# A change to a kernel

A Trainium2 kernel in raw Bass. Each change is traced through the code before it is run; then its result is given, and at the end why.

## The inputs

From the reference program:

~~~python
kernel_name = 'mk_pixart_resid_d1_seqx_r4_b9a11b'
~~~

The reference program's inputs, by name, type and shape:

~~~text
x: float32 [16, 256, 256]
ctx_1024: float32 [16, 120, 256]
condB_pt: float32 [16]
_lenS2: int32 [16]
L0_xcond_W_a: float32 [256, 256]
L0_xcond_W_c: float32 [256, 512]
L0_ffn_w12: float32 [8, 1024, 256]
L0_ffn_w3: float32 [8, 256, 512]
L0_ffn_gate_w: float32 [8, 256]
~~~

## The kernel

This version passes the check below. Parts that the changes do not touch are left out, as marked.

~~~python
import concourse.bass as bass
from concourse import mybir
from contextlib import ExitStack
F32 = mybir.dt.float32
F32R = mybir.dt.float32r
BF16 = mybir.dt.bfloat16
I32 = mybir.dt.int32
ACT = mybir.ActivationFunctionType
ALU = mybir.AluOpType
AX = mybir.AxisListType
ds = bass.ds
P = 128
NB = 16
QT = 2
D = 256
DC = D // P
L = 120
NE = 8
FH = 512
FC = FH // P
TOK = NB * QT * P
WINDOW, DEV_POW, MASKED, EPS = 16.0, 128.0, 1.0e9, 1.0e-5
META = D
IDCOL = META + NE
ROW = 272
CAP = TOK + P
XS_ROWS = NE * CAP + P
NBLK = 2 * TOK // P + NE - 1
TABW = 3
RT = 2 * QT
WE = DC * 2 * FH + FC * D
PC = 1024
EARLY = 6
LATE = NE - EARLY
WCH = 2 * PC
CHUNKS = EARLY * WE // WCH
LATEP = LATE * WE // PC
POOLP = 4
WALL = 2 * NE * WE
LATE0 = 2 * EARLY * WE
W2OFF = 2 * DC * 2 * FH
BIG = 3.0e38
CREDIT = 4
U = 4
PEEL = 8
def done(n):
    return CREDIT + 1 + n
def freed(n, ring):
    return CREDIT + 1 + n - ring
def landed(n, u):
    return (n - u) * (16 // U) + 16
def settle(engine, sem):
    engine.sem_inc(sem, 1)
def link(engine, instruction, sem, value):
    instruction.then_inc(sem, 1)
    engine.wait_ge(sem, value)
def build(nc, x_d, ctx_d, cond_d, len_d, wa_d, wc_d, w_d, gate_d, out_d):
    xs = nc.dram_tensor("expert_rows", [XS_ROWS, ROW], F32, kind="Internal").ap()
    x_v = x_d.rearrange("(b j p) d -> p b j d", j=QT, p=P)
    out_v = out_d[0:TOK, :].rearrange("(b j p) d -> p b j d", j=QT, p=P)
    with ExitStack() as ctx:
        def sem(name):
            return ctx.enter_context(nc.semaphore(name))
        def place(stack):
            return lambda name, shape, dt=F32: stack.enter_context(nc.sbuf_tensor(name, shape, dt))
        sb = place(ctx)
        ident = sb("ident", [P, P])
        tail = sb("tail", [P, ROW])
        tab = sb("tab", [1, NBLK, TABW], I32)
        tailrow = sb("tailrow", [1, NE], I32)
        with ExitStack() as two:
            sb = place(two)
            wall = sb("wall", [P, WALL], F32R)
            xb = sb("xb", [P, U, ROW])
            meta = sb("meta", [P, U, NE + 1])
            xt2 = sb("xt2", [P, 2, 2, DC, P], F32R)
            sil = sb("sil", [P, FH])
# ... lines 78 to 80 left out
        late = wall[:, LATE0:WALL].rearrange("p (q h c) -> p q h c", h=2, c=PC)
        late_raw = late[:, :, 1, :].bitcast(F32)
        with ExitStack() as one:
            sb = place(one)
            sb("early_parts", [P, LATE0])
            room = nc.sbuf_base + 2 * LATE * WE * 4
            xt = sb("x", [P, U, QT, D])
            h = sb("h", [P, 2, QT, D])
            hT = sb("hT", [P, 2, QT, DC, P])
            th = sb("th", [P, QT, D])
            wst = sb("wst", [P, WCH])
            cx = sb("cx", [P, U, DC, L])
            wa = sb("wa", [P, DC, D])
# ... lines 94 to 107 left out
            lidx = sb("lidx", [P, L])
            keep = sb("keep", [P, L])
            bias = sb("bias", [P, L])
            assert nc.sbuf_base <= room
        with ExitStack() as one:
            sb = place(one)
            sb("all_parts", [P, WALL])
            h2T = sb("h2T", [P, QT, DC, P])
            xrow = sb("xrow", [P, U * QT, ROW])
# ... lines 117 to 127 left out
            mv = sb("mv", [P, U, 4, 2])
            ve = sb("ve", [P, 4])
            rstd = sb("rstd", [P, U, 4])
            nmr = sb("nmr", [P, QT])
            mhalf = sb("mhalf", [P, 4])
            sc = sb("sc", [P, RT, NE])
            m12 = sb("m12", [P, 2, RT])
# ... lines 135 to 160 left out
        def bank(name, shape, stack):
            return stack.enter_context(nc.psum_tensor(name, shape, F32))
# ... lines 163 to 181 left out
        s_mat = sem("s_mat")
        s_x = [sem(f"s_xin{i}") for i in range(U)]
        s_cx = [sem(f"s_cx{i}") for i in range(U)]
        s_w = sem("s_w")
        s_res = [sem(f"s_res{i}") for i in range(U)]
        s_fill = sem("s_fill")
        s_scat = sem("s_scat")
        s_rows = sem("s_rows")
        s_late = sem("s_late")
        s_xb = [sem(f"s_xb{i}") for i in range(U)]
        s_add = sem("s_add")
        s_settle_pool = sem("s_settle_pool")
# ... lines 194 to 201 left out
        s_ve = sem("s_ve")
        s_rstd = sem("s_rstd")
        s_h = sem("s_h")
        s_hTp = sem("s_hTp")
        s_hT = sem("s_hT")
# ... lines 207 to 209 left out
        s_kn = sem("s_kn")
        s_vg = sem("s_vg")
        s_s = sem("s_s")
        s_t = sem("s_t")
        s_ex = sem("s_ex")
        s_ri = sem("s_ri")
        s_en = sem("s_en")
        s_eTp = sem("s_eTp")
        s_eT = sem("s_eT")
        s_o = sem("s_o")
        s_th = sem("s_th")
        s_x2 = sem("s_x2")
        s_nmr = sem("s_nmr")
        s_h2 = sem("s_h2")
        s_h2Tp = sem("s_h2Tp")
        s_h2T = sem("s_h2T")
        s_g = sem("s_g")
        s_sc = sem("s_sc")
        s_dm = sem("s_dm")
        s_e2 = sem("s_e2")
        s_occ = sem("s_occ")
        s_p = sem("s_p")
        s_pe = sem("s_pe")
        s_idx = sem("s_idx")
        s_acc = sem("s_acc")
        s_r = sem("s_r")
        s_q = sem("s_q")
        s_whi = sem("s_whi")
        s_wlo = sem("s_wlo")
# ... lines 239 to 241 left out
        s_tab = sem("s_tab")
        s_late_hi = sem("s_late_hi")
        s_late_lo = sem("s_late_lo")
        s_xtp = sem("s_xtp")
        s_meta = sem("s_meta")
        s_xhi = sem("s_xhi")
        s_xlo = sem("s_xlo")
        s_h1 = sem("s_h1")
        s_hh = sem("s_hh")
        s_sil = sem("s_sil")
        s_hid = sem("s_hid")
        s_htp = sem("s_htp")
        s_hhi = sem("s_hhi")
        s_hlo = sem("s_hlo")
        s_y = sem("s_y")
        s_yb = sem("s_yb")
        R_OPS, Q_OPS = 11, 6
        block = ctx.enter_context(nc.Block())
        def start(engine, *sems):
            for s in sems:
                engine.sem_inc(s, CREDIT)
        STEPS1 = NB + 6
        def here(n):
            return not isinstance(n, int) or 0 <= n < NB
        def pair(s, u):
            return u % 2 == 1 and here(s - 5)
        def numbered(s, u):
            return u % 2 == 0 and here(s - 6)
        def chunk(s, u):
            return u % 2 == 0 and (not isinstance(s, int) or s < 2 * CHUNKS)
        def phase1(engine, step):
            for s in range(PEEL):
                step(s, s % U)
            with engine.Fori(PEEL, NB - U + 1, U) as g:
                for u in range(U):
                    step(g + u, u)
            for s in range(NB, STEPS1):
                step(s, s % U)
        STEPS2 = NBLK + 2
        def exists(n):
            return not isinstance(n, int) or 0 <= n < NBLK
        def phase2(engine, step, peel):
            end = peel + (NBLK - peel) // U * U
            for i in range(peel):
                step(i, i % U)
            with engine.Fori(peel, end - U + 1, U) as g:
                for u in range(U):
                    step(g + u, (peel + u) % U)
            for i in range(end, STEPS2):
                step(i, i % U)
        def entry(b, column):
            return tab[0:1, ds(b, 1), column:column + 1].rearrange("a b c -> a (b c)")
        @block.sync
        def _(sp):
            sp.dma_start(cond[:, :], cond_d.rearrange("(a n) -> a n", a=1).to_broadcast([P, NB])).then_inc(s_pos, 16)
            sp.dma_start(leni[:, :], len_d.rearrange("(a n) -> a n", a=1).to_broadcast([P, NB])).then_inc(s_pos, 16)
            def load(b, u):
                if not isinstance(b, int) or b >= U:
                    sp.wait_ge(s_res[u], 4 * (b - u))
                    sp.wait_ge(s_h2, freed(b, U))
                    sp.wait_ge(s_v, freed(b, U))
                sp.dma_start(xt[:, u, :, :], x_v[:, ds(b, 1), :, :].rearrange("p b j d -> p (b j) d")).then_inc(s_x[u], 16)
                sp.dma_start(cx[:, u, :, :], ctx_d[:, ds(b, 1), :, :].rearrange("p b c l -> p (b c) l")).then_inc(s_cx[u], 16)
            def load_chunk(s):
                if not isinstance(s, int) or s >= 2:
                    sp.wait_ge(s_wlo, done(s - 1))
                sp.dma_start(wst[:, :], w_d[:, ds(s * PC, WCH)]).then_inc(s_w, 16)
            def store(b, u):
                sp.wait_ge(s_x2, done(b))
                sp.dma_start(out_v[:, ds(b, 1), :, :].rearrange("p b j d -> p (b j) d"), xt[:, u, :, :]).then_inc(s_res[u], 16)
            load(0, 0)
            sp.dma_start(wc[:, :, :], wc_d).then_inc(s_mat, 16)
            sp.dma_start(wa[:, :, :], wa_d).then_inc(s_mat, 16)
            load_chunk(0)
            sp.dma_start(gw[:, :, :], gate_d).then_inc(s_mat, 16)
            for b in range(1, U):
                load(b, b)
                if b % 2 == 0:
                    load_chunk(b)
            with sp.Fori(U, NB - U + 1, U) as g:
                for u in range(U):
                    if u % 2 == 0:
                        load_chunk(g + u)
                    store(g + (u - U), u)
                    load(g + u, u)
            load_chunk(NB)
            for b in range(NB - U, NB):
                store(b, b % U)
            for u in range(U):
                sp.wait_ge(s_res[u], 16 * (NB // U))
            sp.wait_ge(s_h2, done(NB - 1))
            sp.wait_ge(s_wlo, done(2 * CHUNKS - 1))
            sp.dma_start(late_raw, w_d[:, EARLY * WE:NE * WE].rearrange("p (q c) -> p q c", c=PC)).then_inc(s_late, 16)
            sp.dma_start(xs[NE * CAP:NE * CAP + P, :], tail[:, :]).then_inc(s_fill, 16)
            sp.dma_start(out_d[TOK:TOK + P, :], tail[:, 0:D]).then_inc(s_fill, 16)
            sp.wait_ge(s_tailrow, 1)
            for e in range(NE):
                r = sp.value_load(tailrow[0:1, e:e + 1], min_val=e * CAP, max_val=e * CAP + TOK)
                sp.dma_start(xs[ds(r, P), :], tail[:, :]).then_inc(s_fill, 16)
            sp.wait_ge(s_tab, 1)
            sp.wait_ge(s_scat, 64 * NB)
            sp.wait_ge(s_fill, 16 * (NE + 2))
            def load_block(b, u):
                r = sp.value_load(entry(b, 0), min_val=0, max_val=NE * CAP)
                sp.wait_ge(s_xtp, freed(b, U))
                sp.wait_ge(s_meta, freed(b, U))
                sp.dma_start(xb[:, u, :], xs[ds(r, P), :]).then_inc(s_xb[u], 16)
            for b in range(U):
                load_block(b, b)
# ... lines 351 to 357 left out
        def _(pool):
            start(pool, s_x2, s_rstd, s_rows)
            n = 0
            def made(instruction):
                nonlocal n
                n += 1
                link(pool, instruction, s_iota, n)
# ... lines 365 to 372 left out
            def rest():
                made(pool.memset(ones[:, :], 1.0))
                pool.affine_select(out=tri[:, :], in_=ones[:, :], compare_op=ALU.is_gt, fill=0.0,
                                   base=0, pattern=[[1, P]], channel_multiplier=-1)
                pool.iota(tokid[:, :], pattern=[[P, NB * QT]], base=0, channel_multiplier=1)
                pool.iota(ecap[:, :], pattern=[[CAP, NE]], base=0, channel_multiplier=0, **exact)
                pool.iota(rank8[:, :], pattern=[[-1, NE]], base=NE, channel_multiplier=0, **exact)
                pool.iota(j128[:, :], pattern=[[P, TOK // P]], base=0, channel_multiplier=0, **exact)
                pool.iota(biota[:, :], pattern=[[1, NBLK]], base=0, channel_multiplier=0, **exact)
                pool.memset(one8[:, :], 1.0)
                pool.memset(acc[:, :], 0.0)
                pool.memset(xrow[:, :, META:ROW], 0.0)
                made(pool.memset(tail[:, :], 0.0))
                pool.iota(tail[:, IDCOL:IDCOL + 1].bitcast(I32), pattern=[[0, 1]], base=TOK,
                          channel_multiplier=1).then_inc(s_cst, 1)
            def step(s, u):
                o, uo = s - 2, (u - 2) % U
                h_ = s - 3
                c, uc = s - 6, (u - 6) % U
                def scatter(k, j):
                    tile = uc % 2 * QT + j
                    pool.indirect_dma_start(
                        xs, bass.IndirectOffsetOnAxis(ap=idx[:, uc // 2, k, tile:tile + 1], axis=0),
                        xrow[:, uc * QT + j, :], None).then_inc(s_scat, 16)
                lo, hi = (0 if here(s) else 2), (4 if here(h_) else 2)
                if lo < hi:
                    pool.wait_ge(s_ve, done(s))
                    pool.tensor_tensor(rstd[:, u, lo:hi], ve[:, lo:hi], mhalf[:, lo:hi], ALU.pow).then_inc(s_rstd, 1)
                if isinstance(s, int) and s == 0:
                    rest()
                if here(c):
                    if not isinstance(c, int) or c > 0:
                        pool.wait_ge(s_scat, 64 * c)
                    pool.sem_inc(s_rows, 1)
                    pool.wait_ge(s_idx, done(c))
                    settle(pool, s_settle_pool)
                    scatter(0, 0)
                    scatter(1, 0)
                if here(o):
                    pool.wait_ge(s_th, done(o))
                    pool.tensor_tensor(xt[:, uo, :, :], xt[:, uo, :, :], th[:, :, :], ALU.add).then_inc(s_x2, 1)
                if here(c):
                    scatter(0, 1)
                    scatter(1, 1)
            phase1(pool, step)
            for q in range(POOLP, LATEP):
                pool.wait_ge(s_late_hi, q + 1)
                pool.tensor_tensor(late[:, q, 1, :], late_raw[:, q, :], late[:, q, 0, :].bitcast(F32),
                                   ALU.subtract).then_inc(s_late_lo, 1)
            def step2(i, u):
                k, uk = i - 2, (u - 2) % U
                if exists(k):
                    pool.wait_ge(s_yb, done(k))
                    if not isinstance(k, int) or k > 0:
                        pool.wait_ge(s_add, 16 * k)
                    settle(pool, s_settle_pool)
                    pool.indirect_dma_start(out_d, bass.IndirectOffsetOnAxis(ap=meta[:, uk, NE:NE + 1].bitcast(I32), axis=0),
                                            yb[:, uk % 2, :], None, compute_op=ALU.add).then_inc(s_add, 16)
            pool.wait_ge(s_fill, 16 * (NE + 2))
            for u in range(U):
                pool.wait_ge(s_res[u], 16 * (NB // U))
            phase2(pool, step2, 3)
        @block.scalar
        def _(act):
            start(act, s_vg, s_eT, s_hT, s_h2T, s_e2, s_whi, s_th, s_ex, s_h2, s_xhi, s_hhi, s_sil, s_yb)
            act.wait_ge(s_gdev, 2)
            act.activation(gauss[:, :], gdev[:, :], ACT.Exp, scale=-1.0 / DEV_POW).then_inc(s_gauss, 1)
            act.wait_ge(s_gauss, 1)
            def step(s, u):
                a, ua = s - 1, (u - 1) % U
                o, uo = s - 2, (u - 2) % U
                h_, uh = s - 3, (u - 3) % U
                if here(a):
                    act.wait_ge(s_hTp, done(a))
                    act.wait_ge(s_o, freed(a, 2))
                    act.activation(hT[:, ua % 2, :, :, :], psHT[:, :, :, :], ACT.Copy).then_inc(s_hT, 1)
                if here(o):
                    act.wait_ge(s_eTp, done(o))
                    act.wait_ge(s_o, freed(o, 1))
                    act.activation(eT[:, :, :], psSE[0:L, 2:4, :], ACT.Copy).then_inc(s_eT, 1)
                if chunk(s, u):
                    act.wait_ge(s_w, 8 * s + 16)
                    act.activation(wall[:, ds(s * 2 * PC, 2 * WCH)].rearrange("p (q h c) -> p q h c", h=2, c=PC)[:, :, 0, :],
                                   wst[:, :].rearrange("p (q c) -> p q c", c=PC), ACT.Copy).then_inc(s_whi, 2)
                if here(a):
                    act.wait_ge(s_t, done(a))
                    act.wait_ge(s_en, freed(a, 1))
                    for j in range(QT):
                        e = act.activation(ex[:, j, :], tS[:, j, :], ACT.Exp, bias=tmin[:, j:j + 1], scale=-1.0,
                                           accum_out=rsum[:, j:j + 1])
                    e.then_inc(s_ex, 1)
                if here(h_):
                    act.wait_ge(s_nmr, done(h_))
                    act.wait_ge(s_rows, freed(h_, U - 1))
                    for j in range(QT):
                        norm = act.activation(xrow[:, uh * QT + j, 0:D], xt[:, uh, j, :], ACT.Identity,
                                              bias=nmr[:, j:j + 1], scale=rstd[:, u, 2 + j:3 + j])
                    norm.then_inc(s_h2, 1)
                if here(o):
                    act.wait_ge(s_o, done(o))
                    act.wait_ge(s_x2, freed(o, 1))
                    act.activation(th[:, :, :], psO[:, :, :], ACT.Tanh).then_inc(s_th, 1)
                if pair(s, u):
                    act.wait_ge(s_dm, done(s - 4))
                    act.activation(e2[:, :], dm[:, :], ACT.Exp).then_inc(s_e2, 2)
                if here(s):
                    act.wait_ge(s_v, done(s))
                    act.wait_ge(s_o, freed(s, 2))
                    act.activation(vg[:, u % 2, :], psV[0:L, 0:D], ACT.Copy,
                                   scale=gauss[:, ds(s, 1)]).then_inc(s_vg, 1)
                if here(h_):
                    act.wait_ge(s_h2Tp, done(h_))
                    act.wait_ge(s_g, freed(h_, 1))
                    act.activation(h2T[:, :, :, :], psH2T[:, :, :, :], ACT.Copy).then_inc(s_h2T, 1)
            phase1(act, step)
            act.wait_ge(s_late, 16)
            for q in range(LATEP):
                act.activation(late[:, q, 0, :], late_raw[:, q, :], ACT.Copy).then_inc(s_late_hi, 1)
            def step2(i, u):
                j, k, uk = i - 1, i - 2, (u - 2) % U
                if exists(i):
                    act.wait_ge(s_xtp, done(i))
                    act.wait_ge(s_hh, freed(i, 2))
                    act.activation(xt2[:, u % 2, 0, :, :], psX[:, 0:DC, :], ACT.Copy).then_inc(s_xhi, 1)
                if exists(k):
                    act.wait_ge(s_htp, done(k))
                    act.wait_ge(s_y, freed(k, 1))
                    act.activation(ht2[:, 0, :, :], psHH[:, :, :], ACT.Copy).then_inc(s_hhi, 1)
                if exists(j):
                    act.wait_ge(s_h1, done(j))
                    act.wait_ge(s_hid, freed(j, 1))
                    act.activation(sil[:, :], psH1[:, :], ACT.Silu).then_inc(s_sil, 1)
                if exists(k):
                    e = act.value_load(entry(k, 1), min_val=0, max_val=NE - 1)
                    act.wait_ge(s_y, done(k))
                    if not isinstance(k, int) or k > 1:
                        act.wait_ge(s_add, 16 * (k - 1))
                    act.activation(yb[:, uk % 2, :], psY[:, uk % 2, 0:D], ACT.Copy,
                                   scale=meta[:, uk, ds(e, 1)]).then_inc(s_yb, 1)
            phase2(act, step2, 4)
        @block.vector
        def _(dve):
            start(dve, s_kn, s_ve, s_h, s_t, s_en, s_nmr, s_occ, s_pe, s_idx, s_acc, s_sc, s_dm, s_wlo,
                  s_meta, s_xlo, s_hid, s_hlo)
            dve.wait_ge(s_pos, 32)
            dve.wait_ge(s_cst, 2)
# ... lines 519 to 522 left out
            link(dve, dve.tensor_scalar(gdev[:, :], cond[0:L, :], pcol[0:L, 0:1], None, ALU.subtract), s_gdev, 1)
            dve.tensor_tensor(gdev[:, :], gdev[:, :], gdev[:, :], ALU.mult).then_inc(s_gdev, 1)
            d8 = rank8[:, :].unsqueeze(1).to_broadcast([P, RT, NE])
            def wide(v):
                return v.unsqueeze(2).to_broadcast([P, RT, NE])
            def step(s, u):
# ... lines 529 to 531 left out
                def r_after(n):
                    dve.wait_ge(s_r, R_OPS * (s - 5) + 2 * n)
                def q_after(n, r0):
                    dve.wait_ge(s_q, Q_OPS * r0 + 2 * n)
                if here(h_):
                    dve.wait_ge(s_x2, done(h_))
                    dve.bn_stats(bst[:, 2, :], xt[:, uh, 0, :]).then_inc(s_st2, 1)
                if here(h_):
                    dve.bn_stats(bst[:, 3, :], xt[:, uh, 1, :]).then_inc(s_st2, 1)
                if here(s):
                    dve.wait_ge(s_x[u], landed(s, u))
                    dve.bn_stats(bst[:, 0, :], xt[:, u, 0, :]).then_inc(s_st1, 1)
                    dve.bn_stats(bst[:, 1, :], xt[:, u, 1, :]).then_inc(s_st1, 1)
                if here(h_):
# ... lines 546 to 571 left out
                if lo < hi:
                    if here(h_):
                        dve.wait_ge(s_st2, 4 * h_ + 4)
                    if here(s):
                        dve.wait_ge(s_st1, 4 * s + 4)
                    dve.wait_ge(s_rstd, done(s - 1))
                    dve.tensor_scalar(ve[:, lo:hi], mv[:, u, lo:hi, 1:2].rearrange("p a b -> p (a b)"),
                                      EPS, None, ALU.add).then_inc(s_ve, 1)
                if route:
                    r_after(1)
                    dve.tensor_tensor(rt[:, :, :], sc[:, :, :], wide(m12[:, 0, :]), ALU.is_equal).then_inc(s_r, 2)
                if here(s):
                    dve.tensor_scalar(keep[:, :], lidx[:, :], first[:, ds(s, 1)], -1.0,
                                      ALU.is_ge, ALU.mult).then_inc(s_ms, 1)
                if route:
                    r_after(2)
                    dve.tensor_tensor(rk[:, :, :], rt[:, :, :], d8, ALU.mult).then_inc(s_r, 2)
                if numbered(s, u):
                    q_after(6, s - 6)
                    dve.wait_ge(s_rows, done(s - 8))
                    with nc.allow_low_precision(reason="sums of whole numbers below 2**24 are exact"):
                        dve.tensor_reduce(idx[:, (u - 6) % U // 2, :, :], q8[:, :, :, :], AX.X, ALU.add).then_inc(s_idx, 2)
                    q_after(5, s - 6)
                    dve.tensor_tensor(acc[:, :], acc[:, :], occs[:, :], ALU.add).then_inc(s_acc, 2)
                if here(s):
                    dve.wait_ge(s_ms, 3 * s + 1)
                    dve.scalar_tensor_tensor(out=keep[:, :], in0=lidx[:, :], scalar=last[:, ds(s, 1)], in1=keep[:, :],
                                             op0=ALU.is_le, op1=ALU.mult).then_inc(s_ms, 1)
                if route:
                    r_after(3)
                    dve.tensor_reduce(k12[:, 0, :], rk[:, :, :], AX.X, ALU.max).then_inc(s_r, 2)
                if here(h_):
                    dve.wait_ge(s_rstd, done(s))
                    dve.wait_ge(s_h2, freed(h_, 1))
                    dve.scalar_tensor_tensor(out=nmr[:, :], in0=mv[:, u, 2:4, 0:1].rearrange("p a b -> p (a b)"),
                                             scalar=-1.0, in1=rstd[:, u, 2:4], op0=ALU.mult, op1=ALU.mult).then_inc(s_nmr, 1)
                if route:
                    r_after(4)
                    dve.tensor_tensor(oh[:, 0, :, :], d8, wide(k12[:, 0, :]), ALU.is_equal).then_inc(s_r, 2)
                if here(a):
# ... lines 612 to 614 left out
                    for j in range(QT):
                        t = dve.tensor_tensor_reduce(out=tS[:, j, :], in0=psSE[:, j, 0:L], in1=bias[:, :],
                                                     scale=1.0, scalar=BIG, op0=ALU.add, op1=ALU.min,
                                                     accum_out=tmin[:, j:j + 1])
                    t.then_inc(s_t, 1)
                if route:
                    r_after(5)
                    dve.scalar_tensor_tensor(out=rt[:, :, :], in0=oh[:, 0, :, :], scalar=-BIG, in1=sc[:, :, :],
                                             op0=ALU.mult, op1=ALU.add).then_inc(s_r, 2)
                if here(s):
                    dve.wait_ge(s_rstd, done(s))
                    dve.wait_ge(s_hTp, freed(s, 2))
                    dve.tensor_scalar(h[:, u % 2, 0, :], xt[:, u, 0, :], mv[:, u, 0, 0:1], rstd[:, u, 0:1],
                                      ALU.subtract, ALU.mult)
                if route:
                    r_after(6)
                    dve.tensor_reduce(m12[:, 1, :], rt[:, :, :], AX.X, ALU.max).then_inc(s_r, 2)
                if here(s):
                    dve.tensor_scalar(h[:, u % 2, 1, :], xt[:, u, 1, :], mv[:, u, 1, 0:1], rstd[:, u, 1:2],
                                      ALU.subtract, ALU.mult).then_inc(s_h, 1)
                if route:
                    r_after(7)
                    dve.wait_ge(s_e2, done(s - 6))
                    dve.tensor_tensor(dm[:, :], m12[:, 1, :], m12[:, 0, :], ALU.subtract).then_inc(s_dm, 2)
                    dve.tensor_tensor(rk[:, :, :], rt[:, :, :], wide(m12[:, 1, :]), ALU.is_equal).then_inc(s_r, 2)
                if here(a):
                    dve.wait_ge(s_ex, done(a))
                    dve.reciprocal(rinv[:, :], rsum[:, :]).then_inc(s_ri, 1)
                if route:
                    r_after(8)
                    dve.tensor_tensor(rt[:, :, :], rk[:, :, :], d8, ALU.mult).then_inc(s_r, 2)
                if here(a):
                    dve.wait_ge(s_ri, a + 1)
                    dve.wait_ge(s_eTp, freed(a, 1))
                    dve.tensor_tensor(en[:, :, :], ex[:, :, :], rinv[:, :].unsqueeze(2).to_broadcast([P, QT, L]),
                                      ALU.mult).then_inc(s_en, 1)
                if route:
                    r_after(9)
                    dve.tensor_reduce(k12[:, 1, :], rt[:, :, :], AX.X, ALU.max).then_inc(s_r, 2)
                if here(s):
                    dve.wait_ge(s_ms, 3 * s + 2)
                    dve.wait_ge(s_k, done(s))
                    dve.wait_ge(s_s, freed(s, 1))
                    dve.tensor_tensor(kn[:, :, :], psK[:, :, 0:L],
                                      keep[:, :].unsqueeze(1).to_broadcast([P, DC, L]), ALU.mult).then_inc(s_kn, 1)
                if route:
                    r_after(10)
                    dve.tensor_tensor(oh[:, 1, :, :], d8, wide(k12[:, 1, :]), ALU.is_equal).then_inc(s_r, 2)
                if here(s):
                    dve.tensor_scalar(bias[:, :], keep[:, :], MASKED, MASKED, ALU.mult, ALU.add).then_inc(s_ms, 1)
                if chunk(s, u):
                    dve.wait_ge(s_whi, done(s + 1))
                    parts = wall[:, ds(s * 2 * PC, 2 * WCH)].rearrange("p (q h c) -> p q h c", h=2, c=PC)
                    dve.tensor_tensor(parts[:, :, 1, :], wst[:, :].rearrange("p (q c) -> p q c", c=PC),
                                      parts[:, :, 0, :].bitcast(F32), ALU.subtract).then_inc(s_wlo, 2)
                if route:
                    r_after(11)
                    dve.tensor_tensor(occ[:, :, :], oh[:, 0, :, :], oh[:, 1, :, :], ALU.add).then_inc(s_occ, 2)
                    dve.wait_ge(s_e2, done(s - 4))
                    dve.tensor_scalar(den[:, :], e2[:, :], 1.0, None, ALU.add).then_inc(s_q, 2)
                    dve.tensor_tensor(rt[:, :, :], oh[:, 1, :, :], wide(e2[:, :]), ALU.mult).then_inc(s_q, 2)
                    q_after(1, s - 5)
                    dve.reciprocal(p1[:, :], den[:, :]).then_inc(s_q, 2)
                    q_after(2, s - 5)
                    dve.tensor_tensor(rk[:, :, :], rt[:, :, :], oh[:, 0, :, :], ALU.add).then_inc(s_q, 2)
                    dve.wait_ge(s_occ, done(s - 4))
                    dve.tensor_reduce(occs[:, :], occ[:, :, :].rearrange("p j e -> p e j"), AX.X, ALU.add).then_inc(s_q, 2)
                    dve.tensor_copy(xrow[:, (u - 5) % U * QT:(u - 5) % U * QT + RT, IDCOL:IDCOL + 1].bitcast(I32),
# ... lines 683 to 688 left out
            def t(instruction):
                nonlocal q
                q += 1
                link(dve, instruction, s_tc, q)
# ... lines 693 to 695 left out
            NJ = TOK // P
# ... lines 697 to 707 left out
            def column(c):
                return tab[:, :, c:c + 1].rearrange("a b c -> a (b c)")
# ... lines 710 to 712 left out
            dve.tensor_copy(column(1), eb[:, :])
            dve.tensor_scalar(column(2), eb[:, :], float(2 * WE), None, ALU.mult)
            dve.tensor_scalar(column(0), rowb[:, :], float(NE * CAP), None, ALU.min).then_inc(s_tab, 1)
            for q in range(POOLP):
                dve.wait_ge(s_late_hi, q + 1)
                dve.tensor_tensor(late[:, q, 1, :], late_raw[:, q, :], late[:, q, 0, :].bitcast(F32),
                                  ALU.subtract).then_inc(s_late_lo, 1)
            def step2(i, u):
                j, k = i - 1, i - 2
                if exists(i):
                    dve.wait_ge(s_xb[u], landed(i, u))
                    if not isinstance(i, int) or i >= U:
                        dve.wait_ge(s_add, 16 * (i - U + 1))
                    dve.tensor_copy(meta[:, u, :], xb[:, u, META:IDCOL + 1]).then_inc(s_meta, 1)
                    dve.wait_ge(s_xhi, done(i))
                    dve.tensor_tensor(xt2[:, u % 2, 1, :, :], psX[:, 0:DC, :], xt2[:, u % 2, 0, :, :].bitcast(F32),
                                      ALU.subtract).then_inc(s_xlo, 1)
                if exists(k):
                    dve.wait_ge(s_hhi, done(k))
                    dve.tensor_tensor(ht2[:, 1, :, :], psHH[:, :, :], ht2[:, 0, :, :].bitcast(F32),
                                      ALU.subtract).then_inc(s_hlo, 1)
                if exists(j):
                    dve.wait_ge(s_sil, done(j))
                    dve.wait_ge(s_hh, done(j))
                    dve.wait_ge(s_htp, freed(j, 1))
                    dve.tensor_tensor(hid[:, :], sil[:, :], psH2[:, :], ALU.mult).then_inc(s_hid, 1)
            phase2(dve, step2, 4)
        @block.tensor
        def _(pe):
            start(pe, s_k, s_v, s_eTp, s_hTp, s_h2Tp, s_o, s_p, s_s, s_g, s_xtp, s_htp, s_h1, s_hh, s_y)
            pe.wait_ge(s_mat, 48)
            pe.wait_ge(s_cst, 3)
            pe.wait_ge(s_gauss, 1)
            def step(s, u):
# ... lines 747 to 750 left out
                def old_rows(j):
                    for c in range(DC):
                        pe.matmul(psO[:, j, :], hT[:, uo % 2, j, c, :], wc[:, DC + c, :], start=c == 0, stop=False)
# ... lines 754 to 801 left out
                if here(s):
                    pe.wait_ge(s_cx[u], landed(s, u))
                    pe.wait_ge(s_kn, freed(s, 1))
                    for m in range(DC):
                        for c in range(DC):
                            mm = pe.matmul(psK[:, m, 0:L], wa[:, c, m * P:(m + 1) * P], cx[:, u, c, :],
                                           start=c == 0, stop=c == DC - 1)
                    mm.then_inc(s_k, 1)
                    pe.wait_ge(s_vg, freed(s, 1))
                    for c in range(DC):
                        mm = pe.matmul(psV[0:L, 0:D], cx[:, u, c, :], wc[:, c, :], start=c == 0, stop=c == DC - 1)
                    mm.then_inc(s_v, 1)
                if here(h_):
                    pe.wait_ge(s_h2, done(h_))
                    pe.wait_ge(s_h2T, freed(h_, 1))
                    for j in range(QT):
                        for c in range(DC):
                            mm = pe.transpose(psH2T[:, j, c, :], xrow[:, uh * QT + j, c * P:(c + 1) * P], ident[:, :])
                    mm.then_inc(s_h2Tp, 1)
            phase1(pe, step)
            pe.wait_ge(s_acc, done(NB - 1))
            pe.matmul(total, ones[:, :], acc[:, :], start=True, stop=True).then_inc(s_tot, 1)
            pe.wait_ge(s_tab, 1)
            at_w12, at_w3, at_next = (pe.alloc_register(n) for n in ("at_w12", "at_w3", "at_next"))
            pe.reg_mov(at_w12, 0)
            pe.reg_mov(at_w3, 0)
            pe.reg_mov(at_next, 0)
            pe.wait_ge(s_late_lo, LATEP)
            def step2(i, u):
                j, uj = i - 1, (u - 1) % U
                k, uk = i - 2, (u - 2) % U
                limit = dict(min_val=0, max_val=2 * (NE - 1) * WE)
                if exists(i):
                    pe.wait_ge(s_xb[u], landed(i, u))
                    pe.wait_ge(s_xlo, freed(i, 1))
                    for c in range(DC):
                        mm = pe.transpose(psX[:, c, :], xb[:, u, c * P:(c + 1) * P], ident[:, :])
                    mm.then_inc(s_xtp, 1)
                if exists(k):
                    pe.wait_ge(s_hid, done(k))
                    pe.wait_ge(s_hlo, freed(k, 1))
                    for c in range(FC):
                        mm = pe.transpose(psHH[:, c, :], hid[:, c * P:(c + 1) * P], ident[:, :])
                    mm.then_inc(s_htp, 1)
                if exists(j):
                    w = pe.snap(at_w12, **limit)
                    pe.wait_ge(s_xlo, done(j))
                    for half, (dst, free, out) in enumerate(((psH1, s_sil, s_h1), (psH2, s_hid, s_hh))):
                        pe.wait_ge(free, freed(j, 1))
                        n = 0
                        for xpart, wpart in ((0, 0), (0, 1), (1, 0)):
                            for c in range(DC):
                                mm = pe.matmul(dst[:, :], xt2[:, uj % 2, xpart, c, :],
                                               wall[:, ds(w + ((2 * c + wpart) * PC + half * FH), FH)],
                                               start=n == 0, stop=n == 3 * DC - 1)
                                n += 1
                        mm.then_inc(out, 1)
                if exists(i):
                    pe.reg_load(at_next, entry(i, 2))
                if exists(k):
                    w = pe.snap(at_w3, **limit)
                    pe.wait_ge(s_yb, freed(k, 2))
                    pe.wait_ge(s_hhi, done(k))
                    n = 0
                    for hpart, wpart in ((0, 0), (0, 1), (1, 0)):
                        if hpart == 1:
                            pe.wait_ge(s_hlo, done(k))
                        for c in range(FC):
                            mm = pe.matmul(psY[:, uk % 2, 0:D], ht2[:, hpart, c, :],
                                           wall[:, ds(w + (W2OFF + wpart * PC + c * D), D)],
                                           start=n == 0, stop=n == 3 * FC - 1)
                            n += 1
                    mm.then_inc(s_y, 1)
                pe.reg_mov(at_w3, at_w12)
                pe.reg_mov(at_w12, at_next)
            phase2(pe, step2, 2)
def kernel(x, ctx_1024, condB_pt, _lenS2, L0_xcond_W_a, L0_xcond_W_c, L0_ffn_w12, L0_ffn_w3, L0_ffn_gate_w):
# ... lines 879 to 881 left out
    def chunks(a):
        return a.reshape(-1, P, a.shape[-1]).transpose(1, 0, 2)
    x, cx, wa, wc = (np.asarray(v) for v in (x, ctx_1024, L0_xcond_W_a, L0_xcond_W_c))
# ... lines 885 to 899 left out
    args = [nc.dram_tensor(k, v.shape, mybir.dt.from_np(v.dtype), kind="ExternalInput").ap() for k, v in arrays.items()]
    out = nc.dram_tensor("out_rows", (TOK + P, D), F32, kind="ExternalOutput").ap()
# ... lines 902 to 905 left out
~~~

## The check

Each version is built for the chip and then run in the instruction-level simulator with its race detector on. The run must end, and the outputs must be finite and agree with the reference within bounds. A version can fail by a data race, a semaphore race, a deadlock, NaN or inf, wrong values, a read of memory that it has not written, or a refusal by the build. The simulator fills memory that was never written with NaN and refuses most reads of bytes that still belong to an earlier tile. The race detector takes semaphore waits and drains, with what follows from them, as order. Queue order serves between TensorE's matmuls and transposes, except in the row-tile case below; on another engine it does not order a compute instruction's write after an earlier compute instruction's read, whatever the distance. It also counts as data races, when nothing orders them, two engines on one PSUM bank and 32-partition quadrant, reads included; two matmuls from different row tiles of one tiling mode into one bank and quadrant; and two Pool instructions in which different Q7 cores both read or both write the same 16 partitions, the cores being counted from each operand's start partition. A wait on an engine's compute instruction covers its earlier compute instructions. Most reads of SBUF or PSUM bytes last written under another tensor's name are refused, padding included.

## Change 1, to the kernel above

~~~diff
--- before.py
+++ after.py
@@ -35,7 +35,7 @@
 WCH = 2 * PC
 CHUNKS = EARLY * WE // WCH
 LATEP = LATE * WE // PC
-POOLP = 4
+POOLP = 2
 WALL = 2 * NE * WE
 LATE0 = 2 * EARLY * WE
 W2OFF = 2 * DC * 2 * FH
@@ -68,6 +68,7 @@
         tail = sb("tail", [P, ROW])
         tab = sb("tab", [1, NBLK, TABW], I32)
         tailrow = sb("tailrow", [1, NE], I32)
+        unused = sb("unused", [P, 1])
         with ExitStack() as two:
             sb = place(two)
             wall = sb("wall", [P, WALL], F32R)
@@ -83,8 +84,7 @@
         with ExitStack() as one:
             sb = place(one)
             sb("early_parts", [P, LATE0])
-            room = nc.sbuf_base + 2 * LATE * WE * 4
-            xt = sb("x", [P, U, QT, D])
+            last_piece = nc.sbuf_base + (2 * LATE * WE - 2 * PC) * 4
             h = sb("h", [P, 2, QT, D])
             hT = sb("hT", [P, 2, QT, DC, P])
             th = sb("th", [P, QT, D])
@@ -108,7 +108,12 @@
             lidx = sb("lidx", [P, L])
             keep = sb("keep", [P, L])
             bias = sb("bias", [P, L])
-            assert nc.sbuf_base <= room
+            assert nc.sbuf_base <= last_piece
+        with ExitStack() as one:
+            sb = place(one)
+            sb("before_x", [P, WALL - 2 * PC])
+            xt = sb("x", [P, U, QT, D])
+            assert U * QT * D <= 2 * PC
         with ExitStack() as one:
             sb = place(one)
             sb("all_parts", [P, WALL])
@@ -128,7 +133,7 @@
             mv = sb("mv", [P, U, 4, 2])
             ve = sb("ve", [P, 4])
             rstd = sb("rstd", [P, U, 4])
-            nmr = sb("nmr", [P, QT])
+            nmr = sb("nmr", [P, 2, 4])
             mhalf = sb("mhalf", [P, 4])
             sc = sb("sc", [P, RT, NE])
             m12 = sb("m12", [P, 2, RT])
@@ -187,7 +192,7 @@
         s_fill = sem("s_fill")
         s_scat = sem("s_scat")
         s_rows = sem("s_rows")
-        s_late = sem("s_late")
+        s_late = [sem(f"s_late{i}") for i in range(LATEP)]
         s_xb = [sem(f"s_xb{i}") for i in range(U)]
         s_add = sem("s_add")
         s_settle_pool = sem("s_settle_pool")
@@ -242,6 +247,7 @@
         s_tab = sem("s_tab")
         s_late_hi = sem("s_late_hi")
         s_late_lo = sem("s_late_lo")
+        s_pool_lo = sem("s_pool_lo")
         s_xtp = sem("s_xtp")
         s_meta = sem("s_meta")
         s_xhi = sem("s_xhi")
@@ -268,7 +274,9 @@
         def numbered(s, u):
             return u % 2 == 0 and here(s - 6)
         def chunk(s, u):
-            return u % 2 == 0 and (not isinstance(s, int) or s < 2 * CHUNKS)
+            if not isinstance(s, int):
+                return s // 2 + 1 if u % 2 == 0 else None
+            return {0: 0, 2: 1, 3: 2}.get(s, s // 2 + 1 if s % 2 == 0 and s < NB else None)
         def phase1(engine, step):
             for s in range(PEEL):
                 step(s, s % U)
@@ -302,36 +310,46 @@
                     sp.wait_ge(s_v, freed(b, U))
                 sp.dma_start(xt[:, u, :, :], x_v[:, ds(b, 1), :, :].rearrange("p b j d -> p (b j) d")).then_inc(s_x[u], 16)
                 sp.dma_start(cx[:, u, :, :], ctx_d[:, ds(b, 1), :, :].rearrange("p b c l -> p (b c) l")).then_inc(s_cx[u], 16)
-            def load_chunk(s):
-                if not isinstance(s, int) or s >= 2:
-                    sp.wait_ge(s_wlo, done(s - 1))
-                sp.dma_start(wst[:, :], w_d[:, ds(s * PC, WCH)]).then_inc(s_w, 16)
+            def load_half(n, half):
+                if half == 0 and (not isinstance(n, int) or n > 0):
+                    sp.wait_ge(s_wlo, freed(n, 1))
+                sp.dma_start(wst[:, half * PC:(half + 1) * PC], w_d[:, ds(n * WCH + half * PC, PC)]).then_inc(s_w, 16)
             def store(b, u):
                 sp.wait_ge(s_x2, done(b))
                 sp.dma_start(out_v[:, ds(b, 1), :, :].rearrange("p b j d -> p (b j) d"), xt[:, u, :, :]).then_inc(s_res[u], 16)
             load(0, 0)
+            sp.dma_start(wa[:, :, :], wa_d).then_inc(s_mat, 16)
             sp.dma_start(wc[:, :, :], wc_d).then_inc(s_mat, 16)
-            sp.dma_start(wa[:, :, :], wa_d).then_inc(s_mat, 16)
-            load_chunk(0)
+            load(1, 1)
+            load_half(0, 0)
+            load_half(0, 1)
             sp.dma_start(gw[:, :, :], gate_d).then_inc(s_mat, 16)
-            for b in range(1, U):
-                load(b, b)
-                if b % 2 == 0:
-                    load_chunk(b)
+            load(2, 2)
+            load_half(1, 0)
+            load_half(1, 1)
+            load(3, 3)
+            load_half(2, 0)
+            load_half(2, 1)
             with sp.Fori(U, NB - U + 1, U) as g:
                 for u in range(U):
+                    b = g + u
                     if u % 2 == 0:
-                        load_chunk(g + u)
-                    store(g + (u - U), u)
-                    load(g + u, u)
-            load_chunk(NB)
+                        load_half(b // 2 + 1, 0)
+                    store(b - U, u)
+                    load(b, u)
+                    if u % 2 == 0:
+                        load_half(b // 2 + 1, 1)
             for b in range(NB - U, NB):
                 store(b, b % U)
+            def load_late(q):
+                sp.dma_start(late_raw[:, q, :], w_d[:, EARLY * WE + q * PC:EARLY * WE + (q + 1) * PC]).then_inc(s_late[q], 16)
+            sp.wait_ge(s_wlo, done(CHUNKS - 1))
+            for q in range(LATEP - 1):
+                load_late(q)
+            sp.wait_ge(s_h2, done(NB - 1))
             for u in range(U):
                 sp.wait_ge(s_res[u], 16 * (NB // U))
-            sp.wait_ge(s_h2, done(NB - 1))
-            sp.wait_ge(s_wlo, done(2 * CHUNKS - 1))
-            sp.dma_start(late_raw, w_d[:, EARLY * WE:NE * WE].rearrange("p (q c) -> p q c", c=PC)).then_inc(s_late, 16)
+            load_late(LATEP - 1)
             sp.dma_start(xs[NE * CAP:NE * CAP + P, :], tail[:, :]).then_inc(s_fill, 16)
             sp.dma_start(out_d[TOK:TOK + P, :], tail[:, 0:D]).then_inc(s_fill, 16)
             sp.wait_ge(s_tailrow, 1)
@@ -394,6 +412,11 @@
                     pool.indirect_dma_start(
                         xs, bass.IndirectOffsetOnAxis(ap=idx[:, uc // 2, k, tile:tile + 1], axis=0),
                         xrow[:, uc * QT + j, :], None).then_inc(s_scat, 16)
+                if isinstance(s, int) and s == STEPS1 - 2:
+                    for q in range(POOLP):
+                        pool.wait_ge(s_late_hi, q + 1)
+                        pool.tensor_tensor(late[:, q, 1, :], late_raw[:, q, :], late[:, q, 0, :].bitcast(F32),
+                                           ALU.subtract).then_inc(s_pool_lo, 1)
                 lo, hi = (0 if here(s) else 2), (4 if here(h_) else 2)
                 if lo < hi:
                     pool.wait_ge(s_ve, done(s))
@@ -401,9 +424,10 @@
                 if isinstance(s, int) and s == 0:
                     rest()
                 if here(c):
-                    if not isinstance(c, int) or c > 0:
+                    if not isinstance(c, int) or 0 < c <= NB - U:
                         pool.wait_ge(s_scat, 64 * c)
-                    pool.sem_inc(s_rows, 1)
+                    if not isinstance(c, int) or c <= NB - U:
+                        pool.sem_inc(s_rows, 1)
                     pool.wait_ge(s_idx, done(c))
                     settle(pool, s_settle_pool)
                     scatter(0, 0)
@@ -415,10 +439,6 @@
                     scatter(0, 1)
                     scatter(1, 1)
             phase1(pool, step)
-            for q in range(POOLP, LATEP):
-                pool.wait_ge(s_late_hi, q + 1)
-                pool.tensor_tensor(late[:, q, 1, :], late_raw[:, q, :], late[:, q, 0, :].bitcast(F32),
-                                   ALU.subtract).then_inc(s_late_lo, 1)
             def step2(i, u):
                 k, uk = i - 2, (u - 2) % U
                 if exists(k):
@@ -434,14 +454,20 @@
             phase2(pool, step2, 3)
         @block.scalar
         def _(act):
-            start(act, s_vg, s_eT, s_hT, s_h2T, s_e2, s_whi, s_th, s_ex, s_h2, s_xhi, s_hhi, s_sil, s_yb)
+            start(act, s_h, s_vg, s_eT, s_hT, s_h2T, s_e2, s_whi, s_th, s_ex, s_h2, s_xhi, s_hhi, s_sil, s_yb)
             act.wait_ge(s_gdev, 2)
             act.activation(gauss[:, :], gdev[:, :], ACT.Exp, scale=-1.0 / DEV_POW).then_inc(s_gauss, 1)
             act.wait_ge(s_gauss, 1)
+            def late_hi(pieces):
+                for q in pieces:
+                    act.wait_ge(s_late[q], 16)
+                    act.activation(late[:, q, 0, :], late_raw[:, q, :], ACT.Copy).then_inc(s_late_hi, 1)
             def step(s, u):
                 a, ua = s - 1, (u - 1) % U
                 o, uo = s - 2, (u - 2) % U
                 h_, uh = s - 3, (u - 3) % U
+                if isinstance(s, int) and s == NB + 3:
+                    late_hi(range(LATEP // 2))
                 if here(a):
                     act.wait_ge(s_hTp, done(a))
                     act.wait_ge(s_o, freed(a, 2))
@@ -450,10 +476,11 @@
                     act.wait_ge(s_eTp, done(o))
                     act.wait_ge(s_o, freed(o, 1))
                     act.activation(eT[:, :, :], psSE[0:L, 2:4, :], ACT.Copy).then_inc(s_eT, 1)
-                if chunk(s, u):
-                    act.wait_ge(s_w, 8 * s + 16)
-                    act.activation(wall[:, ds(s * 2 * PC, 2 * WCH)].rearrange("p (q h c) -> p q h c", h=2, c=PC)[:, :, 0, :],
-                                   wst[:, :].rearrange("p (q c) -> p q c", c=PC), ACT.Copy).then_inc(s_whi, 2)
+                n = chunk(s, u)
+                if n is not None:
+                    act.wait_ge(s_w, 32 * n + 32)
+                    act.activation(wall[:, ds(n * 2 * WCH, 2 * WCH)].rearrange("p (q h c) -> p q h c", h=2, c=PC)[:, :, 0, :],
+                                   wst[:, :].rearrange("p (q c) -> p q c", c=PC), ACT.Copy).then_inc(s_whi, 1)
                 if here(a):
                     act.wait_ge(s_t, done(a))
                     act.wait_ge(s_en, freed(a, 1))
@@ -462,16 +489,23 @@
                                            accum_out=rsum[:, j:j + 1])
                     e.then_inc(s_ex, 1)
                 if here(h_):
-                    act.wait_ge(s_nmr, done(h_))
+                    act.wait_ge(s_nmr, done(s))
                     act.wait_ge(s_rows, freed(h_, U - 1))
                     for j in range(QT):
                         norm = act.activation(xrow[:, uh * QT + j, 0:D], xt[:, uh, j, :], ACT.Identity,
-                                              bias=nmr[:, j:j + 1], scale=rstd[:, u, 2 + j:3 + j])
+                                              bias=nmr[:, u % 2, 2 + j:3 + j], scale=rstd[:, u, 2 + j:3 + j])
                     norm.then_inc(s_h2, 1)
                 if here(o):
                     act.wait_ge(s_o, done(o))
                     act.wait_ge(s_x2, freed(o, 1))
                     act.activation(th[:, :, :], psO[:, :, :], ACT.Tanh).then_inc(s_th, 1)
+                if here(s):
+                    act.wait_ge(s_nmr, done(s))
+                    act.wait_ge(s_hTp, freed(s, 2))
+                    for j in range(QT):
+                        norm = act.activation(h[:, u % 2, j, :], xt[:, u, j, :], ACT.Identity,
+                                              bias=nmr[:, u % 2, j:j + 1], scale=rstd[:, u, j:j + 1])
+                    norm.then_inc(s_h, 1)
                 if pair(s, u):
                     act.wait_ge(s_dm, done(s - 4))
                     act.activation(e2[:, :], dm[:, :], ACT.Exp).then_inc(s_e2, 2)
@@ -485,9 +519,8 @@
                     act.wait_ge(s_g, freed(h_, 1))
                     act.activation(h2T[:, :, :, :], psH2T[:, :, :, :], ACT.Copy).then_inc(s_h2T, 1)
             phase1(act, step)
-            act.wait_ge(s_late, 16)
-            for q in range(LATEP):
-                act.activation(late[:, q, 0, :], late_raw[:, q, :], ACT.Copy).then_inc(s_late_hi, 1)
+            late_hi(range(LATEP // 2, LATEP))
+            act.activation(unused[:, :], ident[:, 0:1], ACT.Silu)
             def step2(i, u):
                 j, k, uk = i - 1, i - 2, (u - 2) % U
                 if exists(i):
@@ -512,7 +545,7 @@
             phase2(act, step2, 4)
         @block.vector
         def _(dve):
-            start(dve, s_kn, s_ve, s_h, s_t, s_en, s_nmr, s_occ, s_pe, s_idx, s_acc, s_sc, s_dm, s_wlo,
+            start(dve, s_kn, s_ve, s_t, s_en, s_nmr, s_occ, s_pe, s_idx, s_acc, s_sc, s_dm, s_wlo,
                   s_meta, s_xlo, s_hid, s_hlo)
             dve.wait_ge(s_pos, 32)
             dve.wait_ge(s_cst, 2)
@@ -600,11 +633,10 @@
                 if route:
                     r_after(3)
                     dve.tensor_reduce(k12[:, 0, :], rk[:, :, :], AX.X, ALU.max).then_inc(s_r, 2)
-                if here(h_):
+                if lo < hi:
                     dve.wait_ge(s_rstd, done(s))
-                    dve.wait_ge(s_h2, freed(h_, 1))
-                    dve.scalar_tensor_tensor(out=nmr[:, :], in0=mv[:, u, 2:4, 0:1].rearrange("p a b -> p (a b)"),
-                                             scalar=-1.0, in1=rstd[:, u, 2:4], op0=ALU.mult, op1=ALU.mult).then_inc(s_nmr, 1)
+                    dve.scalar_tensor_tensor(out=nmr[:, u % 2, lo:hi], in0=mv[:, u, lo:hi, 0:1].rearrange("p a b -> p (a b)"),
+                                             scalar=-1.0, in1=rstd[:, u, lo:hi], op0=ALU.mult, op1=ALU.mult).then_inc(s_nmr, 1)
                 if route:
                     r_after(4)
                     dve.tensor_tensor(oh[:, 0, :, :], d8, wide(k12[:, 0, :]), ALU.is_equal).then_inc(s_r, 2)
@@ -621,17 +653,9 @@
                     r_after(5)
                     dve.scalar_tensor_tensor(out=rt[:, :, :], in0=oh[:, 0, :, :], scalar=-BIG, in1=sc[:, :, :],
                                              op0=ALU.mult, op1=ALU.add).then_inc(s_r, 2)
-                if here(s):
-                    dve.wait_ge(s_rstd, done(s))
-                    dve.wait_ge(s_hTp, freed(s, 2))
-                    dve.tensor_scalar(h[:, u % 2, 0, :], xt[:, u, 0, :], mv[:, u, 0, 0:1], rstd[:, u, 0:1],
-                                      ALU.subtract, ALU.mult)
                 if route:
                     r_after(6)
                     dve.tensor_reduce(m12[:, 1, :], rt[:, :, :], AX.X, ALU.max).then_inc(s_r, 2)
-                if here(s):
-                    dve.tensor_scalar(h[:, u % 2, 1, :], xt[:, u, 1, :], mv[:, u, 1, 0:1], rstd[:, u, 1:2],
-                                      ALU.subtract, ALU.mult).then_inc(s_h, 1)
                 if route:
                     r_after(7)
                     dve.wait_ge(s_e2, done(s - 6))
@@ -662,11 +686,12 @@
                     dve.tensor_tensor(oh[:, 1, :, :], d8, wide(k12[:, 1, :]), ALU.is_equal).then_inc(s_r, 2)
                 if here(s):
                     dve.tensor_scalar(bias[:, :], keep[:, :], MASKED, MASKED, ALU.mult, ALU.add).then_inc(s_ms, 1)
-                if chunk(s, u):
-                    dve.wait_ge(s_whi, done(s + 1))
-                    parts = wall[:, ds(s * 2 * PC, 2 * WCH)].rearrange("p (q h c) -> p q h c", h=2, c=PC)
+                n = chunk(s, u)
+                if n is not None:
+                    dve.wait_ge(s_whi, done(n))
+                    parts = wall[:, ds(n * 2 * WCH, 2 * WCH)].rearrange("p (q h c) -> p q h c", h=2, c=PC)
                     dve.tensor_tensor(parts[:, :, 1, :], wst[:, :].rearrange("p (q c) -> p q c", c=PC),
-                                      parts[:, :, 0, :].bitcast(F32), ALU.subtract).then_inc(s_wlo, 2)
+                                      parts[:, :, 0, :].bitcast(F32), ALU.subtract).then_inc(s_wlo, 1)
                 if route:
                     r_after(11)
                     dve.tensor_tensor(occ[:, :, :], oh[:, 0, :, :], oh[:, 1, :, :], ALU.add).then_inc(s_occ, 2)
@@ -713,7 +738,7 @@
             dve.tensor_copy(column(1), eb[:, :])
             dve.tensor_scalar(column(2), eb[:, :], float(2 * WE), None, ALU.mult)
             dve.tensor_scalar(column(0), rowb[:, :], float(NE * CAP), None, ALU.min).then_inc(s_tab, 1)
-            for q in range(POOLP):
+            for q in range(POOLP, LATEP):
                 dve.wait_ge(s_late_hi, q + 1)
                 dve.tensor_tensor(late[:, q, 1, :], late_raw[:, q, :], late[:, q, 0, :].bitcast(F32),
                                   ALU.subtract).then_inc(s_late_lo, 1)
@@ -826,7 +851,6 @@
             pe.reg_mov(at_w12, 0)
             pe.reg_mov(at_w3, 0)
             pe.reg_mov(at_next, 0)
-            pe.wait_ge(s_late_lo, LATEP)
             def step2(i, u):
                 j, uj = i - 1, (u - 1) % U
                 k, uk = i - 2, (u - 2) % U
@@ -844,6 +868,9 @@
                         mm = pe.transpose(psHH[:, c, :], hid[:, c * P:(c + 1) * P], ident[:, :])
                     mm.then_inc(s_htp, 1)
                 if exists(j):
+                    if isinstance(j, int) and j == 0:
+                        pe.wait_ge(s_late_lo, LATEP - POOLP)
+                        pe.wait_ge(s_pool_lo, POOLP)
                     w = pe.snap(at_w12, **limit)
                     pe.wait_ge(s_xlo, done(j))
                     for half, (dst, free, out) in enumerate(((psH1, s_sil, s_h1), (psH2, s_hid, s_hh))):
~~~

### Trace

1. Hunks in order.
   - POOLP goes from 4 to 2. `unused` [P,1] is new.
   - `xt` leaves the early area for the last 2*PC floats of the wall span, and the assert becomes `last_piece`.
   - `nmr` becomes [P,2,4]. `s_late` becomes six semaphores, and `s_pool_lo` is new.
   - `chunk` returns a chunk number. SP loads `wst` by halves and the late pieces one at a time.
   - Pool takes its two late pieces at s == STEPS1-2 and drops some `s_scat` waits and `s_rows` increments.
   - ACT takes over `h`, does half of `late_hi` at s == NB+3, and runs a dummy Silu.
   - DVE loses `h` and two waits, and takes late pieces 2 to 5. PE moves its late wait to j == 0.

2. Constants. WE = 2*1024 + 4*256 = 3072, CHUNKS = 18432/2048 = 9, LATEP = 6, WALL = 49152, LATE0 = 36864. `x` needs 4*2*256 = 2048 = 2*PC floats, so it fills exactly piece q=5 of `late`, both halves. The early area may now use 12288-2048 = 10240 floats without x. Before, it had 12288 with x, so the bound is the same. `unused` and `nmr` add tens of bytes; the total cannot be formed.

3. Chunk numbers. s=0,2,3,4,6 give 0,1,2,3,4; the loop's s=8,10,12,14 give 5,6,7,8: nine chunks. SP loads 0,1,2, then b=4,6..14 gives 3..8. Each chunk adds 32 to `s_w`, and ACT waits 32n+32. Half 0 of n waits `freed(n, 1)` = 4+n, the value after chunk n-1 with unit increments and credit 4. Both halves in flight must land to meet the count, and the next chunk cannot start earlier. Values agree.

4. Can SP's order hang? `gw` is issued before `load_half(1, 0)`, so `s_mat` reaches 48. `load(3, 3)` precedes `load_half(2, 0)`, which waits for DVE's s=2. At b=4, half 1 of chunk 3 follows `load(4, 0)`, which needs `s_h2` of block 0 (ACT s=3); ACT wants chunk 3 only at s=4. b=14: `load(14, 2)` needs `s_h2` of 10, at ACT s=13, while chunk 8 is wanted at s=14. Order holds.

5. `nmr` counts. DVE increments `s_nmr` once per s=0..18, and ACT waits `done(s)` = 5+s. For s<3 columns 0:2 are written, for 3..15 columns 0:4, for 16..18 columns 2:4; ACT reads 0:2 when `here(s)` and 2:4 when `here(h_)`. All read columns are written.

6. With `s_h2` no longer awaited, may DVE overwrite slot u%2 while ACT reads step s-2? At step s-1 DVE runs `dve.wait_ge(s_ex, done(a))` with a=s-2. ACT issues that `ex` in its step s-1, after both normalisations of step s-2, and a wait on a compute instruction covers the engine's earlier compute instructions. At s=18 the previous step has no `a`. There DVE waits `s_x2` of 15, Pool's add waited `s_th` of 15, and ACT issued that Tanh in step 17, after step 16's reads. Closed at both ends. The same chain protects the four slots of `rstd` and `mv`.

7. `h` on ACT. `s_h` gets its credit in ACT's `start`, and its removal from DVE leaves one incrementer. ACT waits `s_nmr` (behind it DVE's `s_rstd` and `s_x`) and `s_hTp` `freed(s, 2)`, the wait DVE lost. Loading x over slot u waits for `s_h2` of the same block, later on ACT. Pool's in-place add waits `s_th`, later too. x*rstd - mean*rstd is the same value, and per-partition scale and bias are legal for ACTIVATE. Could ACT now wait on PE's psO(o) before giving h(s), with PE transposing h(s) first? The PE lines that order these are left out (partly left out: kernel, step).

8. Early late loads. Pieces 0..4 now start after `s_x2` of 15 (through the last store) and `s_wlo` of chunk 8. Who still uses the early area? `wst`: DVE's last subtract is covered, and ACT's copy precedes it. `th` was read by the add itself. `h`, `hT`, `eT`, `vg` and `wc` feed psO(15), before Tanh(15). `kn`, `wa`, `cx`, `keep` and `bias` feed scores of 15, before that. Anything used in route or gate work at s=19 was outside the old waits also, so it cannot have lain there in a passing version. The one class that depended on `s_h2` is what h_=15 touches at s=18: `xt`, now under piece 5, and the statistics buffers. `mv`, `rstd` and `nmr` are printed after `all_parts`; the place of `bst` is left out (partly left out: kernel).

9. Piece 5 waits for `s_h2` of 15 and all four `s_res` at 64, so stores, the adds and both ACT reads of x are finished. DVE's bn_stats of x precede `nmr`. The h=0 halves are written by ACT after `s_late[q]`, inheriting SP's waits. Bytes are then read under `wall` after being written under `wall`.

10. ACT at s=19 runs `late_hi(range(3))` before `e2`. It needs SP, which needs Pool s=17 and DVE s=14; no return path. Pool at s=20 needs `s_late_hi` 2, given at ACT s=19. DVE's waits on `s_rows` reach at most `done(12)` = 17 in printed lines. Credit 4 plus increments for c=0..12 gives 17, and ACT's `freed(15, 3)` is 17. Dropped `s_scat` waits at c=13..15 only guarded those increments; SP still waits for 1024.

11. Split counts: DVE gives `s_late_lo` 4, Pool gives `s_pool_lo` 2. PE's peel is 2, so j=0 at i=1 is an int and both waits run before the first wall matmul. The i=0 transposes use `xb`, `ident` and psX only, after `s_tab` and `s_xb`, behind which lie the phase 1 evacuations and every scatter. ACT's writes to `xt2` over old rows follow `s_xtp`, hence `s_scat`.

12. The dummy Silu reads `ident`, set long before, and writes a byte range nobody else uses. Per the Trainium skill on activation tables it can only move a table switch earlier.

13. Weighing. No printed line yields a failure. The riskiest new access is the load of pieces 0..4 over the early buffers, closed by `sp.wait_ge(s_x2, done(b))` at b=15 together with `s_wlo`; for x it is closed by `s_h2` and `s_res` ahead of piece 5. What remains is the hidden PE order and the hidden place of `bst`. The forecast is a pass.

Verdict before the run: it passes the check (chance of passing: 80 in 100).

### Result

The version passed the check.

## Why change 1 passed

A near version read memory that it had not written, or went out of bounds:

~~~text
RuntimeError: Attempt to read data for sbuf tensor xrow (id: 46) accessed memory that's potentially conflicting with
  - sil (line 65, 
~~~

From that version to this one:

~~~diff
--- before.py
+++ after.py
@@ -69,4 +69,5 @@
         tab = sb("tab", [1, NBLK, TABW], I32)
         tailrow = sb("tailrow", [1, NE], I32)
+        unused = sb("unused", [P, 1])
         with ExitStack() as two:
             sb = place(two)
@@ -520,5 +521,5 @@
             phase1(act, step)
             late_hi(range(LATEP // 2, LATEP))
-            act.activation(sil[:, 0:1], ident[:, 0:1], ACT.Silu)
+            act.activation(unused[:, :], ident[:, 0:1], ACT.Silu)
             def step2(i, u):
                 j, k, uk = i - 1, i - 2, (u - 2) % U
~~~

The easiest place to break was the new `act.activation(unused[:, :], ident[:, 0:1], ACT.Silu)`. ACT runs it after `late_hi(range(LATEP // 2, LATEP))`. The last piece there follows `s_h2` and `s_res`, never `s_scat` of block 15, and Pool scatters block 15 only at s=21. So block 15's rows in `xrow` may still be waiting to be read.

`unused = sb("unused", [P, 1])` is declared before `two`, so its bytes belong to neither phase. `sil` does not have that property. Counted from the end of `wall`, `xb`, `meta` and `xt2` take 4352 + 144 + 4096 = 8592 bytes, where `sil` starts, barring padding. After `all_parts`, `h2T` takes 2048 bytes, and `xrow` spans 2048 to 10752. Barring padding, `sil[:, 0:1]` is byte 6544 of `xrow`: tile 6, column 4, which is block 15 with j=0.

The near version wrote there, and its message reports an `xrow` read conflicting with `sil`. The reader is likely a block 15 scatter, since the message names no instruction. The rule, from the check, is that most reads of bytes last written under another tensor's name are refused.

The ordinary `sil` write is safe because it waits for `s_h1`, behind which stand `s_xb` and `sp.wait_ge(s_scat, 64 * NB)`. A chip run of the near version is not run; by the code it could overwrite a row element before its scatter.

The trace in hindsight. The forecast was right. Step 12 decided the point that the near version exposes: the Silu "writes a byte range nobody else uses". It did not show the allocation scope that makes this so, and step 13 named another access as riskiest.

Step 8 is false in "The one class that depended on `s_h2` is what h_=15 touches at s=18". In DVE's step 18 the `idx` reduce and the `acc` add for numbered(18, 2) come before `nmr`, so the old wait covered them too, along with all of DVE's step 17.

Steps 7 and 8 left the PE order and the place of `bst` open. The pass settles both for this simulated run only.

To carry over. When a dummy instruction is added between two phases whose buffers share bytes, check that its output overlaps nothing the earlier phase's DMAs have still to read, counting byte offsets in both allocation scopes.
